# A change to a kernel

A Trainium2 kernel in raw Bass. Each change is traced through the code before it is run; then its result is given, and at the end why.

## The inputs

The reference program's inputs, by name, type and shape:

~~~text
L0_attn_x: float32 [8, 512, 256]
L0_attn_w_dq: float32 [192, 256]
L0_attn_w_uq: float32 [256, 192]
L0_attn_w_dkv: float32 [64, 256]
L0_attn_w_uk: float32 [256, 64]
L0_attn_w_uv: float32 [256, 64]
L0_attn_w_qr: float32 [1024, 192]
L0_attn_w_kr: float32 [1024, 256]
L0_attn_w_out: float32 [256, 256]
L0_ffn_gate_weight: float32 [32, 256]
L0_ffn_gate_up_proj: float32 [32, 192, 256]
L0_ffn_down_proj: float32 [32, 256, 96]
L0_ffn_merge_groups: int32 [32]
L0_ffn_dominant_experts: int32 [8]
L0_c: float32 [8, 256]
L0_wmod: float32 [256, 1536]
~~~

## The kernel

This version passes the check below. Parts that the changes do not touch are left out, as marked.

~~~python
from contextlib import ExitStack
import numpy as np
import concourse.bass as bass
from concourse import mybir
ALU = mybir.AluOpType
ACT = mybir.ActivationFunctionType
AX_X = mybir.AxisListType.X
F32 = mybir.dt.float32
F32R = mybir.dt.float32r
BF16 = mybir.dt.bfloat16
I32 = mybir.dt.int32
P = 128
B, S, E = 8, 512, 256
H, HD, RD = 16, 16, 64
HALF = RD // 2
CQ, CKV = 192, 64
HG = 4
NG = H // HG
DK = RD + HD
TT = S // P
EC = E // P
SCALE = float(1.0 / np.sqrt(DK))
EPS = 1e-5
NX, TOPK, G, FI = 32, 8, 8, 96
FT = G * FI // P
NROPE = 2 * P
NQ = NG * NROPE + H * HD
MASK_STEP = 31
assert TOPK == 8
HR = P // HG
CON = NG * P
VW = HD + 1
NPAIR = NG // 2
RING = 7
PROD = 3
ST_JOBS = [[(0, 0, 512, 0)], [(1, 128, 384, 0)], [(2, 256, 256, 0), (3, 384, 128, 256)]]
NST = len(ST_JOBS)
ST_W = [sum(w for _, _, w, _ in job) for job in ST_JOBS]
PT_AT = [0, HG * ST_W[0], 0]
PT_COLS = HG * (ST_W[0] + ST_W[1])
MAX_JOBS = [[(3, 0)], [(2, 0)], [(1, 0), (0, 256)]]
NMAX = len(MAX_JOBS)
DOWN_PIECES = [[(a, min((a // P + 1) * P, (g + 1) * FI) - a)
                for a in sorted({g * FI, (((g + 1) * FI - 1) // P) * P}) if a >= g * FI] for g in range(G)]
FUSE = [(c, at, min(512, NQ - at)) for at in (0, NG * NROPE, 512) for c in range(EC)]
QUADS = {"score": HG, "maxima": HG}
ONE_BANK = ("mod", "gates", "fuse", "turn1", "turn2", "latent", "values", "rope", "kcon", "qcon", "shift",
            "logits", "gate", "up", "turn_w", "weigh", "down", "warm")
WARM = [8, 6, 18, 7]
def steps_of(text):
    out = []
    for token in text.split():
        kind, args = token.split(".")
        out.append((kind, *map(int, args)))
    return out
SETUP_ORDER = """
latent.0 latent_hi.0 latent_lo.0 fuse.1 rope.0000 rotate.0000 rope.0001 rotate.0001 combine.000 kcon.00 kcon_hi.00
kcon_lo.00 rope.0010 rotate.0010 rope.0011 rotate.0011 hi.000 lo.000 combine.001 fuse.2 fuse.3 hi.001 lo.001
rope.0100 rotate.0100 qcon.00 qcon_hi.00 qcon_lo.00 rope.0101 rotate.0101 combine.010 values.00 values_out.00
values.01 values_out.01 kcon.01 kcon_hi.01 kcon_lo.01 hi.010 maxima.000 reduce.000 lo.010 rope.0110 rotate.0110
maxima.001 reduce.001 rope.0111 rotate.0111 combine.011 maxima.002 reduce.002 fuse.4 fuse.5 qcon.01 qcon_hi.01
qcon_lo.01 shift.00 shifted.00 hi.011 lo.011 spread. split_ffn.0 split_ffn.1
"""
BODY_ORDER = """
load_next.1 loads.0 maxima.010 rope.0200 reduce.010 score.000 rotate.0200 rope.0201 exp.000 rotate.0201 maxima.011
rope.0210 clear.000 reduce.011 score.001 rope.0211 exp.001 rotate.0210 combine.020 clear.001 maxima.012 rotate.0211
combine.021 value.000 value.001 reduce.012 score.002 hi.020 shift.01 qcon.02 lo.020 exp.002 kcon.02 qcon_hi.02
clear.002 rope.0300 shifted.01 stats1.1 hi.021 qcon_lo.02 kcon_hi.02 score.010 rotate.0300 pow1.1 value.002 exp.010
rope.0301 kcon_lo.02 score.011 attn_out.00 lo.021 rope.0310 rotate.0301 exp.011 maxima.020 clear.010 value.010
rotate.0310 combine.030 reduce.020 score.012 exp.012 norm1.1 rope.0311 maxima.021 qcon.03 rotate.0311 reduce.021
maxima.022 combine.031 clear.011 qcon_hi.03 kcon.03 hi.030 clear.012 qcon_lo.03 lo.030 hi.031 turn1.10 reduce.022
value.011 turn1.11 kcon_hi.03 modulate1.10 shift.02 kcon_lo.03 shifted.02 lo.031 maxima.030 reduce.030 value.012
modulate1.11 low1.10 score.020 exp.020 score.021 low1.11 clear.020 exp.021 attn_out.01 clear.021 rope.1000
maxima.031 rotate.1000 value.020 reduce.031 maxima.032 reduce.032 value.021 score.022 exp.022 shift.03 shifted.03
rope.1001 score.030 clear.022 value.022 rotate.1001 exp.030 attn_out.02 latent.1 latent_hi.1 latent_lo.1 combine.100
score.031 clear.030 value.030 exp.031 score.032 clear.031 rope.1010 exp.032 clear.032 rope.1011 value.031 value.032
hi.100 lo.100 rotate.1010 rotate.1011 kcon.10 kcon_hi.10 attn_out.03 values.10 rope.1100 combine.101 hi.101 mix.00
mix.01 values.11 rotate.1100 kcon_lo.10 qcon.10 mixed.00 mixed.01 values_out.10 qcon_hi.10 lo.101 qcon_lo.10
maxima.100 stats2.0 reduce.100 values_out.11 maxima.101 rope.1101 rope.1110 pow2.0 norm2.0 turn2.00 reduce.101
turn2.01 rotate.1101 modulate2.00 rope.1111 modulate2.01 qcon.11 qcon_hi.11 rotate.1110 combine.110 low2.00
maxima.102 low2.01 logits.0 rotate.1111 logits_copy.0 qcon_lo.11 gate.00 hi.110 combine.111 turn_l.0 lo.110
reduce.102 turned_l.0 tanh.00 hi.111 gate.01 tanh.01 gate.02 tanh.02 gated.00 up.00 up.01 top.0 shift.10 gate.03
gated.01 gated.02 up.02 ex.0 tanh.03 upped.00 top2.0 gate.04 turn_w.0 wT.0 gated.03 upped.01 up.03 gate.05
shifted.10 wT_lo.0 upped.02 weigh.00 weigh.01 up.04 tanh.04 upped.03 gated.04 weigh.02 tanh.05 gated.05 weighed.00
kcon.11 lo.111 up.05 weighed.01 upped.04 weighed.02 weigh.03 weigh.04 weigh.05 upped.05 weighed.03 weighed.04
kcon_hi.11 weighed.05 down.00 kcon_lo.11 down.01 join.00 join.01 store.0
"""
LAST_ORDER = """
 loads.0 maxima.010 rope.0200 reduce.010 score.000 rotate.0200 rope.0201 exp.000 rotate.0201 maxima.011 rope.0210
clear.000 reduce.011 score.001 rope.0211 exp.001 rotate.0210 combine.020 clear.001 maxima.012 rotate.0211
combine.021 value.000 value.001 reduce.012 score.002 hi.020 shift.01 qcon.02 lo.020 exp.002 kcon.02 qcon_hi.02
clear.002 rope.0300 shifted.01 hi.021 qcon_lo.02 kcon_hi.02 score.010 rotate.0300 value.002 exp.010 rope.0301
kcon_lo.02 score.011 attn_out.00 lo.021 rope.0310 rotate.0301 exp.011 maxima.020 clear.010 value.010 rotate.0310
combine.030 reduce.020 score.012 exp.012 rope.0311 maxima.021 qcon.03 rotate.0311 reduce.021 maxima.022 combine.031
clear.011 qcon_hi.03 kcon.03 hi.030 clear.012 qcon_lo.03 lo.030 hi.031 reduce.022 value.011 kcon_hi.03 shift.02
kcon_lo.03 shifted.02 lo.031 maxima.030 reduce.030 value.012 score.020 exp.020 score.021 clear.020 exp.021
attn_out.01 clear.021 maxima.031 value.020 reduce.031 maxima.032 reduce.032 value.021 score.022 exp.022 shift.03
shifted.03 score.030 clear.022 value.022 exp.030 attn_out.02 score.031 clear.030 value.030 exp.031 score.032
clear.031 exp.032 clear.032 warm.00 value.031 value.032 warm.01 attn_out.03 mix.00 mix.01 warm.02 mixed.00 mixed.01
stats2.0 pow2.0 norm2.0 turn2.00 turn2.01 warm.03 modulate2.00 modulate2.01 low2.00 low2.01 logits.0 logits_copy.0
gate.00 turn_l.0 turned_l.0 tanh.00 gate.01 tanh.01 gate.02 tanh.02 gated.00 up.00 up.01 top.0 gate.03 gated.01
gated.02 up.02 ex.0 tanh.03 upped.00 top2.0 gate.04 turn_w.0 wT.0 gated.03 upped.01 up.03 gate.05 wT_lo.0 upped.02
weigh.00 weigh.01 up.04 tanh.04 upped.03 gated.04 weigh.02 tanh.05 gated.05 weighed.00 up.05 weighed.01 upped.04
weighed.02 weigh.03 weigh.04 weigh.05 upped.05 weighed.03 weighed.04 weighed.05 down.00 down.01 join.00 join.01
store.0
"""
def setup_steps():
    out = [("silu",), ("stats1", 0), ("pow1", 0), ("norm1", 0), ("mod",), ("split_d",), ("split_k",), ("turn1", 0, 0), ("turn1", 0, 1),
           ("gates",), ("modulate1", 0, 0), ("low1", 0, 0), ("modulate1", 0, 1), ("low1", 0, 1), ("fuse", 0), ("split_uv",)]
    return out + steps_of(SETUP_ORDER)
def ring_places(steps):
    place, n = {}, 0
    for s in steps:
        if s[0] in QUADS:
            for h in range(QUADS[s[0]]):
                place[(*s, h)] = n
                n += 1
        elif s[0] in ONE_BANK or (s[0] == "mix" and s[2] == 1):
            place[s] = n
            n += 1
    return place, n
SETUP, FIRST, LAST = setup_steps(), steps_of(BODY_ORDER), steps_of(LAST_ORDER)
PLACES = {}
for _name, _steps in (("setup", SETUP), ("body", FIRST), ("last", LAST)):
    PLACES[_name] = ring_places(_steps)
NSETUP, NBODY = PLACES["setup"][1], PLACES["body"][1]
assert NBODY % RING == 0
class Count:
    def __init__(self, sem, per, by=1):
        self.sem, self.per, self.by = sem, per, by
    def at(self, b, ahead, k):
        return b * (self.per * self.by) + (ahead * self.per + k + 1) * self.by
def block_program(nc, x, wu_t, w_dq, wk_t, wdkv_t, wuk_t, wuv_t, wo_p, gw_t, gup_t, dn_t, groups, chosen,
                  c_t, wmod, cos_t, sin_t, out):
    gates_dram = nc.dram_tensor("gates_scratch", [B, 2 * E], F32, kind="Internal").ap()
    ctx = ExitStack()
    with ctx:
        def sb(name, shape, dt=F32):
            return ctx.enter_context(nc.sbuf_tensor(name, shape, dt))
        def sem(name):
            return ctx.enter_context(nc.semaphore(name))
# ... lines 142 to 148 left out
        wo = sb("wo", [P, NPAIR, E])
# ... lines 150 to 153 left out
        gate_bc = sb("gate_bc", [P, 2 * E])
        ident = sb("ident", [P, P])
        mask_q, mask_k = sb("mask_q", [P, P], BF16), sb("mask_k", [P, P], BF16)
        half_neg = sb("half_neg", [P, TT])
        xn = sb("xn", [P, TT, E])
        xr = sb("xr", [P, TT, E])
        hf = xn[:, :, :].rearrange("p (c t) e -> p c (t e)", c=EC)
        h1_hi, h1_lo = sb("h1_hi", [P, EC, S], F32R), sb("h1_lo", [P, EC, S], F32R)
        h2_hi, h2_lo = sb("h2_hi", [P, EC, S], F32R), sb("h2_lo", [P, EC, S], F32R)
        ckv = sb("ckv", [P, S], F32R)
        vals = sb("vals", [P, TT, 2, H // 2, VW])
        prod = sb("prod", [P, PROD, 2, S])
        rows = sb("rows", [P, 2, 2, 2, 2, S], F32R)
        cont = sb("cont", [P, 2, 4, S], F32R)
        pt = sb("pt", [P, PT_COLS])
        inner = pt[:, 0:FT * S].rearrange("p (k s) -> p k s", k=FT)
        room = sb("room", [P, 4, S])
        turned_out = room[:, 0, :].rearrange("p (n m) -> p n m", m=HR)
        norm_out = room[:, 1, :].rearrange("p (n m) -> p n m", m=HR)
        on = room[:, 2:4, :]
        small = sb("small", [P, 128])
        sum2 = room[:, 1, :].rearrange("p (t e) -> p t e", t=2)
        wT = sb("wT", [P, S], F32R)
        mcol = sb("mcol", [P, TT, P])
        cst = sb("cst", [P, 6])
        keep16, one16, sgn16, rest16, sgn64, rest64 = (cst[:, i:i + 1] for i in range(6))
        stat, mv = small[:, 0:24].rearrange("p (t k) -> p t k", t=TT), small[:, 24:32].rearrange("p (t k) -> p t k", t=TT)
        veps, rstd = small[:, 32:36], small[:, 36:40]
        lg, ex, rest = (room[:, 0, i * TT * NX:(i + 1) * TT * NX].rearrange("p (t n) -> p t n", t=TT) for i in range(3))
        lgT = room[0:NX, 2, :]
        top8 = small[:, 40:72].rearrange("p (t k) -> p t k", t=TT)
        mx, den, rden = small[:, 72:76], small[:, 76:80], small[:, 80:84]
        rsum = small[:, 84:100]
        scT = sb("scT", [P, EC, B])
        ct = sb("ct", [P, EC, B])
# ... lines 189 to 192 left out
        def flat(tile, dims):
            return tile.rearrange(f"{dims} -> {dims[0]} ({dims[2:]})")
        def chunks(area, at, c, n):
            return area[:, at:at + c * n].rearrange("p (c n) -> p c n", c=c)
        xr_flat, room_flat = flat(xr[:, :, :], "p t e"), flat(room[:, :, :], "p a s")
        dn_flat, wdq_st = flat(dn[:, :, :], "p k e"), wo[:, :, :]
        wu_main = dn_flat[:, 0:NQ]
# ... lines 200 to 208 left out
        ring = [ctx.enter_context(nc.psum_tensor(f"ring{i}", [P, 512], F32)) for i in range(RING)]
        av = ctx.enter_context(nc.psum_tensor("av", [P, 512], F32))
        ld_wo, ld_d, ld_mod, ld_q, ld_k, ld_tab, ld_small, ld_ffn, ld_down, ld_idx = (
            sem(n) for n in ("ld_wo", "ld_d", "ld_mod", "ld_q", "ld_k", "ld_tab", "ld_small", "ld_ffn", "ld_down", "ld_idx"))
        x_loaded = Count(sem("x_loaded"), 1, 16)
        res_loaded = Count(sem("res_loaded"), 1, 16)
        gate_loaded = Count(sem("gate_loaded"), 1, 16)
# ... lines 216 to 223 left out
        normed = [Count(sem(f"normed{i}"), 1) for i in (1, 2)]
        lo_ready = [Count(sem(f"h{i}_lo_ready"), EC) for i in (1, 2)]
        latent_ready = Count(sem("latent_ready"), 1)
        rotated = Count(sem("rotated"), 4 * NG)
        k_ready = Count(sem("k_ready"), NG)
        q_lo = Count(sem("q_lo"), NG)
        max_read = Count(sem("max_read"), NG * NMAX * HG)
        shifted = Count(sem("shifted"), NG)
        av_read = Count(sem("av_read"), NG)
        sums_inverted = Count(sem("sums_inverted"), NG)
        normalised = Count(sem("normalised"), NG)
        pair_ready = Count(sem("pair_ready"), NPAIR)
        mix_gated = Count(sem("mix_gated"), 2)
        mix_added = Count(sem("mix_added"), 2)
        logits_copied, logits_turned = Count(sem("logits_copied"), 1), Count(sem("logits_turned"), 1)
        logits_read = Count(sem("logits_read"), 1)
        row_max = Count(sem("row_max"), 1)
        logits_shifted = Count(sem("logits_shifted"), 1)
        top_found = Count(sem("top_found"), 1)
        top_removed = Count(sem("top_removed"), 1)
        top_summed = Count(sem("top_summed"), 1)
        sum_inverted = Count(sem("sum_inverted"), 1)
        top_kept = Count(sem("top_kept"), 1)
        weights_ready = Count(sem("weights_ready"), 1)
        wT_lo_ready = Count(sem("wT_lo_ready"), 1)
# ... lines 249 to 278 left out
        N_SMALL = 7
        def full_value(b, part, place):
            if part == "setup":
                return place + 1
            return b * NBODY + (NSETUP + place + 1)
        def bank(part, place):
            return ring[(place if part == "setup" else NSETUP + place) % RING]
        def wait_full(e, b, part, step):
            place = PLACES[part][0][step]
            e.wait_ge(full_sem, full_value(b, part, place))
            return bank(part, place)
        def wait(e, count, b, ahead, k):
            v = count.at(b, ahead, k)
            if not isinstance(v, int) or v > 0:
                e.wait_ge(count.sem, v)
        def wait_alone(e, count, b, ahead, k):
            wait(e, count, b, ahead, k)
            e.sem_inc(waits_passed, 1)
        def reader(step):
            kind, ahead = step[0], step[1] if len(step) > 1 else 0
            return {
                "turn1": lambda: (turned[0], ahead, step[2]),
                "turn2": lambda: (turned[1], ahead, step[2]),
                "latent": lambda: (latent_ready, ahead, 0),
                "values": lambda: (vals_ready, ahead, step[2]),
                "rope": lambda: (rotated, ahead, 4 * step[2] + 2 * step[3] + step[4]),
                "kcon": lambda: (k_ready, ahead, step[2]),
                "qcon": lambda: (q_lo, ahead, step[2]),
                "score": lambda: (exp_ready, ahead, (step[2] * NST + step[3]) * HG + step[4]),
                "maxima": lambda: (max_read, ahead, (step[2] * NMAX + step[3]) * HG + step[4]),
                "shift": lambda: (shifted, ahead, step[2]),
                "mix": lambda: (mix_gated, ahead, step[2]),
                "logits": lambda: (logits_copied, ahead, 0),
                "gate": lambda: (gate_used, ahead, step[2]),
                "up": lambda: (up_used, ahead, step[2]),
                "turn_w": lambda: (wT_lo_ready, ahead, 0),
                "weigh": lambda: (inner_ready, ahead, step[2]),
                "down": lambda: (down_gated, ahead, step[2]),
            }[kind]()
        ORDER = {part: sorted(PLACES[part][0], key=PLACES[part][0].get) for part in PLACES}
        SETUP_READ = {("mod",): (mod_read, 1), ("gates",): (gates_read, 1),
                      **{("fuse", i): (fuse_read, i + 1) for i in range(len(FUSE))}}
        def last_use(b, part, step):
            place = PLACES[part][0][step]
# ... lines 323 to 325 left out
            elif part == "setup":
                prev = None
            elif isinstance(b, int) and b == 0:
                prev, shift = ORDER["setup"][back], 0
            else:
                prev, shift = ORDER["body"][back], -1
            if prev is not None and prev[0] == "warm":
# ... lines 333 to 337 left out
        def wait_latest(e, b, wanted):
            latest = {}
            for count, ahead, k in wanted:
                name = id(count)
                if name not in latest or (ahead, k) > latest[name][1:]:
                    latest[name] = (count, ahead, k)
            for count, ahead, k in latest.values():
                wait(e, count, b, ahead, k)
        def take_banks(e, b, part, steps, also=()):
            used = [last_use(b, part, step) for step in steps]
            for u in used:
                if u in SETUP_READ:
                    e.wait_ge(*SETUP_READ[u])
            wait_latest(e, b, [u for u in used if u is not None and u not in SETUP_READ] + list(also))
            return [bank(part, PLACES[part][0][step]) for step in steps]
        def take_bank(e, b, part, step, also=()):
            return take_banks(e, b, part, [step], also)[0]
        def heads_free(e, b, part, ahead, g):
            if part != "setup":
                wait_full(e, b, part, ("score", 0, ahead * NG + g - 2, NST - 1, HG - 1))
        def parts(program):
            def run(e):
                program(e, 0, "setup", SETUP)
                program(e, 0, "body", FIRST)
                with e.Fori(1, B - 1) as b:
                    program(e, b, "body", FIRST)
                program(e, B - 1, "last", LAST)
            return run
        block = ctx.enter_context(nc.Block())
        @block.sync
        def _(sp):
            def x_rows(b, ahead):
                return x[bass.ds(b + ahead, 1), :, :].rearrange("o (t p) e -> p (o t) e", p=P)
            sp.dma_start(idx_sb[:, :], chosen).then_inc(ld_idx, 16)
            sp.dma_start(ct[:, :, :], c_t.rearrange("(c p) b -> p c b", p=P)).then_inc(ld_mod, 16)
            sp.dma_start(wmod_st, wmod.rearrange("(c p) n -> p c n", p=P)).then_inc(ld_mod, 16)
            sp.dma_start(xn[:, :, :], x_rows(0, 0)).then_inc(x_loaded.sem, 16)
            sp.dma_start(wd_st, wdkv_t.rearrange("(c p) n -> p c n", p=P)).then_inc(ld_d, 16)
            for c in range(EC):
# ... lines 377 to 400 left out
            sp.wait_ge(fuse_read, len(FUSE))
            sp.dma_start(wo[:, :, :], wo_p.rearrange("g p e -> p g e")).then_inc(ld_wo, 16)
            for g in range(G):
                for row, n in DOWN_PIECES[g]:
# ... lines 405 to 411 left out
            def program(sp, b, part, steps):
                for step in steps:
                    kind, ahead = step[0], step[1] if len(step) > 1 else 0
                    if kind == "loads":
                        wait_alone(sp, stored, b, ahead - 1, 0)
                        wait_alone(sp, down_gated, b, ahead - 1, 1)
                        sp.dma_start(xr[:, :, :], x_rows(b, ahead)).then_inc(res_loaded.sem, 16)
                        sp.dma_start(gate_bc[:, :], gates_dram[bass.ds(b + ahead, 1), :].broadcast_to([P, 2 * E]))\
                          .then_inc(gate_loaded.sem, 16)
                    elif kind == "load_next":
                        if isinstance(b, int) and b == 0:
                            wait_alone(sp, lo_ready[0], b, 0, 1)
                        else:
                            wait_alone(sp, lo_ready[1], b, -1, 1)
                        sp.dma_start(xn[:, :, :], x_rows(b, ahead)).then_inc(x_loaded.sem, 16)
                    elif kind == "store":
                        wait_alone(sp, down_added, b, ahead, 1)
                        sp.dma_start(out[bass.ds(b + ahead, 1), :, :].rearrange("o (t p) e -> p (o t) e", p=P),
                                     xr[:, :, :]).then_inc(stored.sem, 16)
            parts(program)(sp)
            sp.wait_ge(stored.sem, 16 * B)
        @block.gpsimd
        def _(pool):
            pool.memset(ident[:, :], 0.0).then_inc(pool_setup, 1)
            pool.memset(mask_st[:, 0, :], 2.0 ** MASK_STEP)
            pool.memset(mask_st[:, 1, :], 0.0).then_inc(pool_setup, 1)
            pool.memset(half_neg[:, :], -0.5)
            pool.memset(mcol[:, :, :], 0.0)
            pool.memset(vals[:, :, :, :, HD:VW], 1.0)
            pool.wait_ge(pool_setup, 2)
            pool.affine_select(out=ident[:, :], in_=ident[:, :], compare_op=ALU.not_equal, fill=1.0, base=0,
                               pattern=[[-1, P]], channel_multiplier=1).then_inc(pool_setup, 1)
            pool.wait_ge(pool_setup, 3)
            pool.sem_inc(consts_ready, 1)
            fine = mask_st.rearrange("p a (n i) -> p a n i", i=P // HR)
            pool.affine_select(out=fine[:, 0, :, :], in_=fine[:, 0, :, :], compare_op=ALU.is_ge, fill=0.0, base=0,
                               pattern=[[-1, HR], [0, P // HR]], channel_multiplier=1)
            pool.iota(gnum, pattern=[[1, G]], base=0,
                      channel_multiplier=0, allow_small_or_imprecise_dtypes=True).then_inc(pool_setup, 1)
            pool.wait_ge(pool_setup, 4)
            for i in range(P // HR):
                for side, fill in ((0, 2.0 ** (-MASK_STEP * i)), (1, -(2.0 ** (MASK_STEP * i)))):
# ... lines 454 to 456 left out
            def program(pool, b, part, steps):
                for step in steps:
                    kind, ahead = step[0], step[1] if len(step) > 1 else 0
                    if kind in ("pow1", "pow2"):
                        i = int(kind[-1]) - 1
                        wait(pool, var_ready[i], b, ahead, 0)
                        pool.tensor_tensor(rstd, veps, half_neg[:, :], ALU.pow).then_inc(rstd_ready[i].sem, 1)
                    elif kind == "combine":
                        g, t = step[2:]
                        s = 4 * g + 2 * t
                        one, two = prod[:, s % PROD, :, :], prod[:, (s + 1) % PROD, :, :]
                        wait(pool, rotated, b, ahead, s + 1)
                        pool.tensor_tensor(two[:, 1, :], one[:, 0, :], two[:, 1, :], ALU.subtract)
                        pool.tensor_tensor(two[:, 0, :], two[:, 0, :], one[:, 1, :], ALU.add).then_inc(combined.sem, 1)
                    elif kind == "lo":
                        g, t = step[2:]
                        par, two = g % 2, prod[:, (4 * g + 2 * t + 1) % PROD, :, :]
                        wait(pool, rope_hi, b, ahead, 2 * g + t)
                        pool.tensor_tensor(rows[:, par, t, 1, :, :], two, rows[:, par, t, 0, :, :].bitcast(F32), ALU.subtract)\
                            .then_inc(rope_lo.sem, 1)
                    elif kind == "clear":
                        g, n = step[2:]
                        w = ST_W[n]
                        wait_alone(pool, exp_ready, b, ahead, (g * NST + n) * HG + HG - 1)
                        own = pt[:, PT_AT[n]:PT_AT[n] + HG * w].rearrange("p (h q) -> p h q", h=HG)
                        for _, _, _, at in ST_JOBS[n]:
                            diagonal = own[:, :, at:at + P]
                            last = pool.affine_select(out=diagonal, in_=diagonal, compare_op=ALU.is_ge, fill=0.0, base=0,
                                                      pattern=[[0, HG], [1, P]], channel_multiplier=-1)
                        last.then_inc(cleared.sem, 1)
            parts(program)(pool)
        @block.scalar
        def _(sc):
            def program(sc, b, part, steps):
                for step in steps:
                    kind, ahead = step[0], step[1] if len(step) > 1 else 0
                    if kind == "silu":
                        sc.wait_ge(ld_mod, 32)
                        sc.activation(scT[:, :, :], ct[:, :, :], ACT.Tanh, scale=0.5).then_inc(tanh_c_ready, 1)
                    elif kind == "split_d":
# ... lines 497 to 502 left out
                        sc.activation(wd_hi[:, :, :].rearrange("p c (r n) -> p c r n", r=2),
                                      wd_st.unsqueeze(2).broadcast_to([P, EC, 2, CKV]), ACT.Copy).then_inc(keys_hi_ready, 1)
                    elif kind == "split_k":
                        sc.wait_ge(ld_k, 16 * EC)
# ... lines 507 to 559 left out
                    elif kind == "values_out":
                        i = step[2]
                        wait(sc, value_added, b, ahead - 1, NG * NST - 1)
                        ps = wait_full(sc, b, part, ("values", ahead, i))
                        sc.activation(vals[:, 2 * i:2 * i + 2, :, :, 0:HD].rearrange("p t a k d -> p t (a k) d"),
                                      ps[:, :].rearrange("p (t k d) -> p t k d", t=2, d=HD), ACT.Copy)\
# ... lines 566 to 572 left out
                    elif kind == "kcon_hi":
                        g = step[2]
                        heads_free(sc, b, part, ahead, g)
                        ps = wait_full(sc, b, part, ("kcon", ahead, g))
                        sc.activation(cont[:, g % 2, 1, :], ps[:, :], ACT.Identity, scale=keep16, bias=one16)
                        sc.activation(cont[:, g % 2, 0, :], ps[:, :], ACT.Copy, scale=sgn16).then_inc(k_scaled.sem, 1)
# ... lines 579 to 601 left out
                    elif kind == "tanh":
                        k = step[2]
                        if k == 0:
                            wait(sc, value_added, b, ahead, NG * NST - 1)
                        ps = wait_full(sc, b, part, ("gate", ahead, k))
                        sc.activation(inner[:, k, :], ps[:, :], ACT.Tanh, scale=0.5).then_inc(tanh_ready.sem, 1)
            parts(program)(sc)
        @block.vector
        def _(ve):
            chained = [0]
            def chain(instruction):
                chained[0] += 1
                instruction.then_inc(setup_chain, 1)
                ve.wait_ge(setup_chain, chained[0])
# ... lines 616 to 630 left out
            def program(ve, b, part, steps):
                for step in steps:
                    kind, ahead = step[0], step[1] if len(step) > 1 else 0
                    if kind == "silu":
                        ve.wait_ge(tanh_c_ready, 1)
                        chain(ve.scalar_tensor_tensor(scT[:, :, :], scT[:, :, :], 1.0, ct[:, :, :], ALU.add, ALU.mult))
                        ve.tensor_scalar(scT[:, :, :], scT[:, :, :], 0.5, None, ALU.mult).then_inc(silu_ready, 1)
                    elif kind == "split_d":
                        ve.wait_ge(keys_hi_ready, 1)
# ... lines 640 to 668 left out
                    elif kind == "gates":
# ... lines 670 to 677 left out
                        ve.scalar_tensor_tensor(gates, gates, -1.0, gates_abs,
                                                ALU.add, ALU.mult).then_inc(gates_ready, 1)
                    elif kind == "spread":
                        ve.wait_ge(ld_small, 16 * N_SMALL)
# ... lines 682 to 707 left out
                    elif kind in ("stats1", "stats2"):
# ... lines 709 to 718 left out
                        wait(ve, aggregated[i], b, ahead, 0)
                        ve.tensor_scalar(veps, mv[:, :, 1], EPS, None, ALU.add).then_inc(var_ready[i].sem, 1)
                    elif kind in ("norm1", "norm2"):
                        i = int(kind[-1]) - 1
# ... lines 723 to 728 left out
                    elif kind in ("low1", "low2"):
# ... lines 730 to 732 left out
                        ve.tensor_tensor(lo[:, c, :], hf[:, c, :], hi[:, c, :].bitcast(F32), ALU.subtract)\
                          .then_inc(lo_ready[i].sem, 1)
                    elif kind == "latent_lo":
                        ps = bank(part, PLACES[part][0][("latent", ahead)])
# ... lines 737 to 739 left out
                    elif kind == "rotate":
# ... lines 741 to 745 left out
                        prev, back = (s - PROD, 0) if s >= PROD else (4 * NG - 1 - (4 * NG - 1 - s) % PROD, -1)
                        wait(ve, rope_lo if prev % 2 else combined, b, ahead + back, prev // 2)
                        ps = wait_full(ve, b, part, ("rope", ahead, g, t, half))
                        ve.tensor_tensor(prod[:, s % PROD, :, :], ps[:, :].unsqueeze(1).broadcast_to([P, 2, S]),
                                         table[:, :, :], ALU.mult).then_inc(rotated.sem, 1)
                    elif kind == "kcon_lo":
                        g = step[2]
                        ps = bank(part, PLACES[part][0][("kcon", ahead, g)])
                        wait(ve, k_scaled, b, ahead, g)
                        ve.scalar_tensor_tensor(cont[:, g % 2, 0, :], ps[:, :], rest16, cont[:, g % 2, 0, :].bitcast(F32),
                                                ALU.mult, ALU.add).then_inc(k_ready.sem, 1)
                    elif kind == "qcon_lo":
                        g = step[2]
# ... lines 759 to 774 left out
                    elif kind == "shifted":
# ... lines 776 to 779 left out
                        ve.scalar_tensor_tensor(lo, lo.bitcast(F32), keep16, ps[:, :], ALU.mult, ALU.subtract)\
                          .then_inc(shifted.sem, 1)
                    elif kind == "attn_out":
                        g = step[2]
                        wait_alone(ve, normalised, b, ahead, g - 1)
# ... lines 785 to 788 left out
                        wait(ve, av_read, b, ahead, g)
                        ve.reciprocal(rsum, turned_out[:, :, HD]).then_inc(sums_inverted.sem, 1)
                        wait(ve, sums_inverted, b, ahead, g)
                        at = (g % 2) * HD
                        ve.tensor_tensor(norm_out[:, :, at:at + HD], turned_out[:, :, 0:HD],
                                         rsum.unsqueeze(2).broadcast_to([P, S // HR, HD]), ALU.mult).then_inc(normalised.sem, 1)
                        if g % 2:
                            wait(ve, normalised, b, ahead, g)
                            ve.transpose(on[:, g // 2, :], room[:, 1, :]).then_inc(pair_ready.sem, 1)
                    elif kind == "mixed":
                        i = step[2]
                        if i == 0:
                            wait(ve, gate_loaded, b, ahead, 0)
                            wait(ve, res_loaded, b, ahead, 0)
                            wait(ve, pair_ready, b, ahead, NPAIR - 1)
                            wait(ve, mix_filled, b, ahead, 0)
                            ps = av
                        else:
                            ps = wait_full(ve, b, part, ("mix", ahead, i))
                        gate = gate_bc[:, 0:E].unsqueeze(1).broadcast_to([P, 2, E])
                        ve.tensor_tensor(sum2[:, :, :], ps[:, :].rearrange("p (t e) -> p t e", t=2), gate, ALU.mult)\
                          .then_inc(mix_gated.sem, 1)
                        wait(ve, mix_gated, b, ahead, i)
                        ve.tensor_tensor(xr[:, 2 * i:2 * i + 2, :], xr[:, 2 * i:2 * i + 2, :], sum2[:, :, :], ALU.add)\
                          .then_inc(mix_added.sem, 1)
                        wait_alone(ve, mix_added, b, ahead, i)
                        for t in (2 * i, 2 * i + 1):
                            last = ve.bn_stats(stat[:, t, :], xr[:, t, :])
                        if i == 1:
                            last.then_inc(stats_read[1].sem, 1)
                    elif kind == "turned_l":
                        wait(ve, logits_turned, b, ahead, 0)
                        ve.tensor_copy(lg, av[:, 0:TT * NX].rearrange("p (t n) -> p t n", t=TT)).then_inc(logits_read.sem, 1)
                    elif kind == "top":
                        bc = lambda v: v.unsqueeze(2).broadcast_to([P, TT, NX])
                        wait(ve, logits_read, b, ahead, 0)
                        ve.reduce_max(mx, lg, AX_X).then_inc(row_max.sem, 1)
                        wait(ve, row_max, b, ahead, 0)
                        ve.tensor_tensor(lg, lg, bc(mx), ALU.subtract).then_inc(logits_shifted.sem, 1)
                    elif kind == "top2":
                        bc = lambda v: v.unsqueeze(2).broadcast_to([P, TT, NX])
                        wait_alone(ve, top_exp, b, ahead, 0)
                        for t in range(TT):
# ... lines 832 to 865 left out
                    elif kind == "weighed":
# ... lines 867 to 869 left out
                        act = inner[:, k, :]
                        ve.tensor_tensor(act, act, ps[:, :], ALU.mult).then_inc(inner_ready.sem, 1)
                    elif kind == "join":
                        i = step[2]
# ... lines 874 to 883 left out
        def _(pe):
            def three(ps, whi, wlo, xhi, xlo, ready=lambda c: None):
                for c in range(EC):
                    ready(c)
                    pe.matmul(ps, wlo(c), xhi(c), start=c == 0, stop=False)
                    pe.matmul(ps, whi(c), xlo(c), start=False, stop=False)
                    last = pe.matmul(ps, whi(c), xhi(c), start=False, stop=c == EC - 1)
                return last
            def columns(hi, lo, c0, n):
                return (lambda c: hi[:, c, c0:c0 + n]), (lambda c: lo[:, c, c0:c0 + n])
            rows1 = (lambda c: h1_hi[:, c, :]), (lambda c: h1_lo[:, c, :])
            rows2 = (lambda c: h2_hi[:, c, :]), (lambda c: h2_lo[:, c, :])
            def heads_of(g, k_part, q_part):
                par = g % 2
                k = cont[:, par, k_part, :] if isinstance(k_part, int) else rows[:, par, 0, k_part[0], k_part[1], :]
                q = cont[:, par, q_part, :] if isinstance(q_part, int) else rows[:, par, 1, q_part[0], q_part[1], :]
                return k, q
            SCORE_PARTS = [((0, 0), (0, 0)), ((0, 1), (0, 1)), (0, 2), ((1, 0), (0, 0)), ((1, 1), (0, 1)),
                           ((0, 0), (1, 0)), ((0, 1), (1, 1)), (1, 3)]
            MAX_PARTS = SCORE_PARTS[0:3]
            def program(pe, b, part, steps):
                for step in steps:
# ... lines 906 to 944 left out
                    elif kind == "latent":
# ... lines 946 to 948 left out
                        three(ps[:, :], *columns(wd_hi, wd_lo, 0, 2 * CKV), *rows1,
                              ready=lambda c: wait(pe, lo_ready[0], b, ahead, c)).then_inc(full_sem, 1)
                    elif kind == "rope":
                        g, t, half = step[2:]
# ... lines 953 to 957 left out
                        three(ps[:, :], *columns(hi, lo, g * NROPE + half * P, P), *rows1,
                              ready=lambda c: first and wait(pe, lo_ready[0], b, ahead, c)).then_inc(full_sem, 1)
                    elif kind == "kcon":
                        g = step[2]
# ... lines 962 to 967 left out
                    elif kind == "qcon":
                        g = step[2]
                        if part == "setup":
                            pe.wait_ge(fuse_read, len(FUSE) if g else 2 * EC)
                        ps = take_bank(pe, b, part, step)
                        three(ps[:, :], *columns(wq_hi, wq_lo, NG * NROPE + g * P, P), *rows1).then_inc(full_sem, 1)
# ... lines 974 to 1017 left out
                    elif kind == "score":
# ... lines 1019 to 1023 left out
                        for p, parts_of in enumerate(SCORE_PARTS):
                            k, q = heads_of(g, *parts_of)
                            for j, q0, w, at in ST_JOBS[n]:
                                done = p == len(SCORE_PARTS) - 1 and at == ST_JOBS[n][-1][3]
                                for h in range(HG):
# ... lines 1029 to 1031 left out
                                    last = pe.matmul(places[h][:, at:at + w], k[head, j * P:(j + 1) * P], q[head, q0:q0 + w],
                                                     start=p == 0 and at == 0, stop=done, skip_group_check=True)
                                    if done:
                                        last.then_inc(full_sem, 1)
                    elif kind == "value":
                        g, n = step[2:]
                        if n == 0:
                            if g > 0:
                                wait(pe, av_read, b, ahead, g - 1)
                            else:
                                wait(pe, logits_read, b, ahead - 1, 0)
                                wait(pe, vals_ready, b, ahead, 1)
                        wait(pe, cleared, b, ahead, g * NST + n)
                        for j, q0, w, at in ST_JOBS[n]:
                            for h in range(HG):
                                own = PT_AT[n] + h * ST_W[n] + at
                                last = pe.matmul(av[HR * h:HR * h + VW, q0:q0 + w], vals[:, j, g % 2, (g // 2) * HG + h, :],
                                                 pt[:, own:own + w], start=j == 0, stop=j == TT - 1, skip_group_check=True)
                        last.then_inc(value_added.sem, 1)
                    elif kind == "mix":
                        i = step[2]
                        if isinstance(b, int) and b == 0 and i == 0:
                            pe.wait_ge(ld_wo, 16)
                        if i == 0:
                            wait(pe, pair_ready, b, ahead, NPAIR - 1)
                        ps = take_bank(pe, b, part, step) if i else av
                        for t in range(2):
                            tok = (2 * i + t) * P
                            for pair in range(NPAIR):
                                last = pe.matmul(ps[:, t * E:(t + 1) * E], on[:, pair, tok:tok + P], wo[:, pair, :],
                                                 start=pair == 0, stop=pair == NPAIR - 1)
                        last.then_inc(full_sem if i else mix_filled.sem, 1)
                    elif kind == "warm":
                        ps = take_bank(pe, b, part, step)
                        for _ in range(WARM[step[2]]):
                            last = pe.matmul(ps[:, :], gu_hi[:, 0, 0:P], wq_hi[:, 0, 0:S], start=True, stop=True)
                        last.then_inc(full_sem, 1)
                    elif kind == "logits":
                        ps = take_bank(pe, b, part, step)
                        three(ps[0:NX, :], *columns(gw_hi, gw_lo, 0, NX), *rows2,
                              ready=lambda c: wait(pe, lo_ready[1], b, ahead, c)).then_inc(full_sem, 1)
                    elif kind == "turn_l":
                        wait_alone(pe, logits_copied, b, ahead, 0)
                        wait_alone(pe, mix_gated, b, ahead, 0)
                        for t in range(TT):
                            last = pe.transpose(av[:, t * NX:(t + 1) * NX], lgT[:, t * P:(t + 1) * P], ident[0:NX, 0:NX])
                        last.then_inc(logits_turned.sem, 1)
                    elif kind in ("gate", "up"):
                        k = step[2]
                        if isinstance(b, int) and b == 0 and k == 0:
                            pe.wait_ge(ffn_split, EC)
                        ps = take_bank(pe, b, part, step, [(lo_ready[1], ahead, EC - 1)] if k == 0 else ())
                        at = (kind == "up") * G * FI + k * P
                        three(ps[:, :], *columns(gu_hi, gu_lo, at, P), *rows2).then_inc(full_sem, 1)
                    elif kind == "turn_w":
                        wait(pe, weights_ready, b, ahead, 0)
# ... lines 1088 to 1091 left out
                    elif kind == "weigh":
                        k = step[2]
                        wait(pe, wT_lo_ready, b, ahead, 0)
                        if isinstance(b, int) and b == 0 and k == 0:
                            pe.wait_ge(spread_ready, 1)
                        ps = take_bank(pe, b, part, step)
# ... lines 1098 to 1112 left out
_OUT = (B, S, E)
def kernel(L0_attn_x, L0_attn_w_dq, L0_attn_w_uq, L0_attn_w_dkv, L0_attn_w_uk, L0_attn_w_uv, L0_attn_w_qr,
# ... lines 1115 to 1118 left out
    def rope_rows(w):
        w = np.asarray(w)
        return w.reshape(NG, HG, 2, HALF, w.shape[1]).transpose(0, 2, 3, 1, 4).reshape(NG * NROPE, w.shape[1])
    def content_rows(w):
        w = np.asarray(w)
        return w.reshape(NG, HG, HD, w.shape[1]).transpose(0, 2, 1, 3).reshape(H * HD, w.shape[1])
    inv_freq = (1.0 / 10000.0 ** (np.arange(0, RD, 2, dtype=np.float32) / np.float32(RD))).astype(np.float32)
    angle = inv_freq[:, None] * np.arange(S, dtype=np.float32)[None, :]
    wo = np.asarray(L0_attn_w_out).T.reshape(NPAIR, 2, HG, HD, E).transpose(0, 2, 1, 3, 4)
# ... lines 1128 to 1149 left out
    for name, a in data.items():
        a = np.ascontiguousarray(a)
        arrays[f"{name}_dram"] = a
        args.append(nc.dram_tensor(f"{name}_dram", a.shape, mybir.dt.from_np(a.dtype), kind="ExternalInput").ap())
    out = nc.dram_tensor("out_dram", _OUT, F32, kind="ExternalOutput").ap()
# ... lines 1155 to 1158 left out
~~~

## The check

Each version is built for the chip and then run in the instruction-level simulator with its race detector on. The run must end, and the outputs must be finite and agree with the reference within bounds. A version can fail by a data race, a semaphore race, a deadlock, NaN or inf, wrong values, a read of memory that it has not written, or a refusal by the build. The simulator fills memory that was never written with NaN and refuses most reads of bytes that still belong to an earlier tile. The race detector takes semaphore waits and drains, with what follows from them, as order. Queue order serves between TensorE's matmuls and transposes, except in the row-tile case below; on another engine it does not order a compute instruction's write after an earlier compute instruction's read, whatever the distance. It also counts as data races, when nothing orders them, two engines on one PSUM bank and 32-partition quadrant, reads included; two matmuls from different row tiles of one tiling mode into one bank and quadrant; and two Pool instructions in which different Q7 cores both read or both write the same 16 partitions, the cores being counted from each operand's start partition. A wait on an engine's compute instruction covers its earlier compute instructions. Most reads of SBUF or PSUM bytes last written under another tensor's name are refused, padding included.

## Change 1, to the kernel above

~~~diff
--- before.py
+++ after.py
@@ -96,7 +96,7 @@
 kcon_lo.03 shifted.02 lo.031 maxima.030 reduce.030 value.012 score.020 exp.020 score.021 clear.020 exp.021
 attn_out.01 clear.021 maxima.031 value.020 reduce.031 maxima.032 reduce.032 value.021 score.022 exp.022 shift.03
 shifted.03 score.030 clear.022 value.022 exp.030 attn_out.02 score.031 clear.030 value.030 exp.031 score.032
-clear.031 exp.032 clear.032 warm.00 value.031 value.032 warm.01 attn_out.03 mix.00 mix.01 warm.02 mixed.00 mixed.01
+clear.031 exp.032 clear.032 warm.00 value.031 value.032 warm.01 attn_out.03 wofold.0 mix.00 mix.01 warm.02 mixed.00 mixed.01
 stats2.0 pow2.0 norm2.0 turn2.00 turn2.01 warm.03 modulate2.00 modulate2.01 low2.00 low2.01 logits.0 logits_copy.0
 gate.00 turn_l.0 turned_l.0 tanh.00 gate.01 tanh.01 gate.02 tanh.02 gated.00 up.00 up.01 top.0 gate.03 gated.01
 gated.02 up.02 ex.0 tanh.03 upped.00 top2.0 gate.04 turn_w.0 wT.0 gated.03 upped.01 up.03 gate.05 wT_lo.0 upped.02
@@ -173,6 +173,7 @@
         on = room[:, 2:4, :]
         small = sb("small", [P, 128])
         sum2 = room[:, 1, :].rearrange("p (t e) -> p t e", t=2)
+        wo_gated = xn[:, 0:NPAIR, :]
         wT = sb("wT", [P, S], F32R)
         mcol = sb("mcol", [P, TT, P])
         cst = sb("cst", [P, 6])
@@ -233,7 +234,7 @@
         sums_inverted = Count(sem("sums_inverted"), NG)
         normalised = Count(sem("normalised"), NG)
         pair_ready = Count(sem("pair_ready"), NPAIR)
-        mix_gated = Count(sem("mix_gated"), 2)
+        wo_ready = Count(sem("wo_ready"), 1)
         mix_added = Count(sem("mix_added"), 2)
         logits_copied, logits_turned = Count(sem("logits_copied"), 1), Count(sem("logits_turned"), 1)
         logits_read = Count(sem("logits_read"), 1)
@@ -307,7 +308,7 @@
                 "score": lambda: (exp_ready, ahead, (step[2] * NST + step[3]) * HG + step[4]),
                 "maxima": lambda: (max_read, ahead, (step[2] * NMAX + step[3]) * HG + step[4]),
                 "shift": lambda: (shifted, ahead, step[2]),
-                "mix": lambda: (mix_gated, ahead, step[2]),
+                "mix": lambda: (mix_added, ahead, step[2]),
                 "logits": lambda: (logits_copied, ahead, 0),
                 "gate": lambda: (gate_used, ahead, step[2]),
                 "up": lambda: (up_used, ahead, step[2]),
@@ -474,6 +475,16 @@
                         wait(pool, rope_hi, b, ahead, 2 * g + t)
                         pool.tensor_tensor(rows[:, par, t, 1, :, :], two, rows[:, par, t, 0, :, :].bitcast(F32), ALU.subtract)\
                             .then_inc(rope_lo.sem, 1)
+                    elif kind == "wofold":
+                        if isinstance(b, int) and b == 0:
+                            pool.wait_ge(ld_wo, 16)
+                        wait(pool, gate_loaded, b, ahead, 0)
+                        if part == "last":
+                            wait_alone(pool, lo_ready[1], b, ahead - 1, EC - 1)
+                        else:
+                            wait_alone(pool, lo_ready[0], b, ahead + 1, EC - 1)
+                        pool.tensor_tensor(wo_gated, wo[:, :, :], gate_bc[:, 0:E].unsqueeze(1).broadcast_to([P, NPAIR, E]),
+                                           ALU.mult).then_inc(wo_ready.sem, 1)
                     elif kind == "clear":
                         g, n = step[2:]
                         w = ST_W[n]
@@ -798,19 +809,14 @@
                     elif kind == "mixed":
                         i = step[2]
                         if i == 0:
-                            wait(ve, gate_loaded, b, ahead, 0)
                             wait(ve, res_loaded, b, ahead, 0)
                             wait(ve, pair_ready, b, ahead, NPAIR - 1)
                             wait(ve, mix_filled, b, ahead, 0)
                             ps = av
                         else:
                             ps = wait_full(ve, b, part, ("mix", ahead, i))
-                        gate = gate_bc[:, 0:E].unsqueeze(1).broadcast_to([P, 2, E])
-                        ve.tensor_tensor(sum2[:, :, :], ps[:, :].rearrange("p (t e) -> p t e", t=2), gate, ALU.mult)\
-                          .then_inc(mix_gated.sem, 1)
-                        wait(ve, mix_gated, b, ahead, i)
-                        ve.tensor_tensor(xr[:, 2 * i:2 * i + 2, :], xr[:, 2 * i:2 * i + 2, :], sum2[:, :, :], ALU.add)\
-                          .then_inc(mix_added.sem, 1)
+                        ve.tensor_tensor(xr[:, 2 * i:2 * i + 2, :], xr[:, 2 * i:2 * i + 2, :],
+                                         ps[:, :].rearrange("p (t e) -> p t e", t=2), ALU.add).then_inc(mix_added.sem, 1)
                         wait_alone(ve, mix_added, b, ahead, i)
                         for t in (2 * i, 2 * i + 1):
                             last = ve.bn_stats(stat[:, t, :], xr[:, t, :])
@@ -1050,15 +1056,14 @@
                         last.then_inc(value_added.sem, 1)
                     elif kind == "mix":
                         i = step[2]
-                        if isinstance(b, int) and b == 0 and i == 0:
-                            pe.wait_ge(ld_wo, 16)
                         if i == 0:
+                            wait(pe, wo_ready, b, ahead, 0)
                             wait(pe, pair_ready, b, ahead, NPAIR - 1)
                         ps = take_bank(pe, b, part, step) if i else av
                         for t in range(2):
                             tok = (2 * i + t) * P
                             for pair in range(NPAIR):
-                                last = pe.matmul(ps[:, t * E:(t + 1) * E], on[:, pair, tok:tok + P], wo[:, pair, :],
+                                last = pe.matmul(ps[:, t * E:(t + 1) * E], on[:, pair, tok:tok + P], wo_gated[:, pair, :],
                                                  start=pair == 0, stop=pair == NPAIR - 1)
                         last.then_inc(full_sem if i else mix_filled.sem, 1)
                     elif kind == "warm":
@@ -1072,7 +1077,7 @@
                               ready=lambda c: wait(pe, lo_ready[1], b, ahead, c)).then_inc(full_sem, 1)
                     elif kind == "turn_l":
                         wait_alone(pe, logits_copied, b, ahead, 0)
-                        wait_alone(pe, mix_gated, b, ahead, 0)
+                        wait_alone(pe, mix_added, b, ahead, 0)
                         for t in range(TT):
                             last = pe.transpose(av[:, t * NX:(t + 1) * NX], lgT[:, t * P:(t + 1) * P], ident[0:NX, 0:NX])
                         last.then_inc(logits_turned.sem, 1)
~~~

### Trace

1. The diff hunk by hunk:
- Order text: adds the token `wofold.0` between `attn_out.03` and `mix.00`, in the lines starting at 96.
- Names: `wo_gated = xn[:, 0:NPAIR, :]`, a view of `xn` of 2 x 256 fp32 per partition (2048 bytes), no new allocation.
- Counts: `mix_gated` goes, `wo_ready = Count(sem("wo_ready"), 1)` comes, so the semaphore total is unchanged.
- `reader`: a bank used by `mix` is now released by `mix_added`.
- Pool: new `wofold` branch, waiting on `ld_wo`, `gate_loaded` and `lo_ready`, then writing `wo_gated` and incrementing `wo_ready`.
- Vector `mixed`: the gate multiply, the `gate_loaded` wait and the `mix_gated` wait go; one add reads PSUM and `xr`.
- TensorE `mix`: the `ld_wo` wait goes, `wait(pe, wo_ready, b, ahead, 0)` comes, and the moving operand becomes `wo_gated`.
- TensorE `turn_l`: waits on `mix_added` instead of `mix_gated`.

2. Order text. Which string holds the changed line? The context lines are `kcon_lo.03 shifted.02 lo.031 maxima.030 reduce.030 value.012 score.020 exp.020 score.021 clear.020 exp.021` and `clear.031 exp.032 clear.032 warm.00 value.031 value.032 warm.01`. The `warm` tokens occur only in `LAST_ORDER`, so the token enters `LAST_ORDER`. In `BODY_ORDER` the matching stretch reads `attn_out.03 values.10 rope.1100 combine.101 hi.101 mix.00` and is not in the diff. `steps_of("wofold.0")` gives `("wofold", 0)`, which parses properly, with `ahead` = 0.

3. Is `wofold` put into the body by another printed line? `SETUP, FIRST, LAST = setup_steps(), steps_of(BODY_ORDER), steps_of(LAST_ORDER)` is the only source of steps. `setup_steps` adds only setup kinds. `parts` runs `program(e, 0, "body", FIRST)`, then `FIRST` for b = 1 to 6, then `program(e, B - 1, "last", LAST)`. So Pool meets `wofold` once, at b = 7. The branch has an `else` arm waiting on `lo_ready[0]` one block ahead, meant for a body part, but no body step reaches it.

4. Ring numbering. `ONE_BANK` and `QUADS` do not hold `wofold`, so places do not move, and `assert NBODY % RING == 0` sees the same number. The bank choice of every step is unchanged.

5. The view and its operands. `wo` is `[P, NPAIR, E]` = `[128, 2, 256]` fp32; `gate_bc[:, 0:E].unsqueeze(1).broadcast_to([P, NPAIR, E])` has the same shape; the output is `xn[:, 0:2, :]`, also `[128, 2, 256]`. All three are in SBUF, so the Trainium skill's PSUM page, which keeps GpSimd away from PSUM, raises nothing here. The name underneath is `xn`, which the loads write under the same tensor.

6. TensorE at b = 0, body. The steps before `mix.00` are unchanged by the diff. At `mix.00`, `if i == 0:` leads to `wait(pe, wo_ready, b, ahead, 0)`. `Count.at(0, 0, 0)` = 0 * 1 + (0 + 0 + 1) * 1 = 1, and since 1 > 0 the helper emits `wait_ge(wo_ready, 1)`. The only increment printed is `.then_inc(wo_ready.sem, 1)` in Pool's `wofold`. The semaphore is 0 there.

7. Can Pool reach its last part while TensorE stands at that wait? Pool's body steps after `combine.101` are `lo.101`, then `pow2.0`. The latter does `wait(pool, var_ready[i], b, ahead, 0)` with i = 1, b = 0, value 1. `var_ready[1]` is raised in Vector's `stats2.0`, by `ve.tensor_scalar(veps, mv[:, :, 1], EPS, None, ALU.add)`. Vector reaches `stats2.0` after `mixed.00`.

8. Vector at `mixed.00`, b = 0: `wait(ve, mix_filled, b, ahead, 0)` asks for 1. `mix_filled` is raised by `last.then_inc(full_sem if i else mix_filled.sem, 1)` at the end of TensorE's `mix.00`, which is behind the wait of step 6. The cycle is TensorE on Pool, Pool on Vector, Vector on TensorE. Moreover, Pool's needed step lies seven blocks later: `combine.110` alone wants `rotated` at 16 + 6 = 22, which needs `rope.1101`, after both mixes on TensorE.

9. Could an engine outside the cycle free it? ScalarE and SP never increment `wo_ready`. SP's `store.0` wants `down_added` from this same block, and its next `loads` wants `stored`. Neither goes on.

10. Does some changed access run before TensorE stops? `wo_gated` is neither written nor read before then. The new add in `mixed` comes after its `mix_filled` wait. `turn_l` comes after the mix. A bank reuse governed by `mix_added` needs a finished `mix.01`; in block 0 before `mix.00` the banks trace back to setup or earlier body uses, and those readers are unchanged. Part of `last_use` is left out, but its bank-to-step mapping is not altered by the diff.

11. The remaining counts, for completeness. `mix_added` has per = 2 with one increment per i, the same totals as `mix_gated`, so `turn_l` asks 1 at b = 0, after the first add has read `av`; that closes the reuse of `av`. The Vector add has one PSUM input and one SBUF input, which stays within the Trainium skill's PSUM rule of at most one tensor input from PSUM for VectorE.

12. The last part by numbers. `lo_ready[1].at(7, -1, 1)` = 14 + (-2 + 1 + 1) = 14, met after seven blocks. `wo_ready.at(7, 0, 0)` = 8, yet only one `wofold` ever runs, so the total would be 1. The last block could not pass its mix either, even if the earlier ones did.

13. Weighing. No printed line makes the build refuse an operand, and no new access runs before the stop. The wait of step 6 is unsatisfiable on every schedule, in the first block, and precedes any value or race question about `wo_gated`. The forecast is a hang at `mix.00` of block 0.

Verdict before the run: it deadlocks (chance of passing: 2 in 100).

### Result

The version deadlocked.

~~~text
DeadlockException: Deadlock detected!
simulate(): machine quiescent with 14 timeline(s) still parked — deadlock:
  Core 0: DVE waits for PE, PE waits for PL, PL waits for DVE.
  The program has branches, so an instruction said to be still to come may never run.
  Core 0: DVE is stuck at I-1788 (TensorTensor, kernel.py:818): mix_filled (Sem117) is 0 and must be >= 1. PE I-4007 (Matmult, kernel.py:1066) would add 1, but comes 4 instructions after I-4003, where PE is stuck; 2 more instructions would add to it.
  Core 0: PE is stuck at I-4003 (EventSemaphore, just befo
~~~

## Trying a fix

Steps 2, 3 and 6 found it: `BODY_ORDER` lacks `wofold.0`. PE's I-4003 is step 6's `wo_ready` wait; Vector's I-1788, wanting `mix_filled` 1 at 0, is step 8; "PL waits for DVE" is step 7. The body needs one fold before each `mix.00`. The message is cut at I-4003.

~~~diff
--- before.py
+++ after.py
@@ -75,5 +75,5 @@
 rope.1001 score.030 clear.022 value.022 rotate.1001 exp.030 attn_out.02 latent.1 latent_hi.1 latent_lo.1 combine.100
 score.031 clear.030 value.030 exp.031 score.032 clear.031 rope.1010 exp.032 clear.032 rope.1011 value.031 value.032
-hi.100 lo.100 rotate.1010 rotate.1011 kcon.10 kcon_hi.10 attn_out.03 values.10 rope.1100 combine.101 hi.101 mix.00
+hi.100 lo.100 rotate.1010 rotate.1011 kcon.10 kcon_hi.10 attn_out.03 wofold.0 values.10 rope.1100 combine.101 hi.101 mix.00
 mix.01 values.11 rotate.1100 kcon_lo.10 qcon.10 mixed.00 mixed.01 values_out.10 qcon_hi.10 lo.101 qcon_lo.10
 maxima.100 stats2.0 reduce.100 values_out.11 maxima.101 rope.1101 rope.1110 pow2.0 norm2.0 turn2.00 reduce.101
~~~

Seven body folds and one last fold give `wo_ready` b + 1 before each mix. The body fold asks `lo_ready[0]` for 2b + 4, reached by the earlier `low1.11`, so `xn` is free. `norm2.0` likely rewrites `xn` only after Vector has seen `mix.01` full. Ring places stay. The risk is a hidden use of `xn`, or a hidden dependence on the removed waits; both look small. Chance of passing: 88 in 100.

The patched version passed the check.

The run confirms that one `wofold.0` in `BODY_ORDER` lets every block pass its mix; the patched version was not run on a chip. It cures the fault and keeps the whole change. It gives up a little freedom: `combine.101` queues behind the fold on Pool. Other places between `low1.11` and `mix.00` would likely do. That `norm2.0` rewrites `xn` late was a guess at left-out lines; the pass agrees with it but does not prove it.

## Why change 1 failed

The rule comes from the code's `wait_ge`: a wait for a count ends only if enough increments can be reached without passing that wait. Before the change `mix` waited for no fold: TensorE waited on `ld_wo`, which a load raises, and Vector applied the gate itself after its `gate_loaded` wait. A chip would be harmed too: the Trainium skill's page on debugging hangs lists an unsatisfiable semaphore wait as a usual cause. Not run on a chip.

The trace in hindsight. The forecast was right, and by the real cause. Steps 2 and 3 decided it; steps 6 to 8 carried it to the cycle that the message names, and all five hold. The recounted values hold as well: `wo_ready` 1 at b = 0 and 8 at b = 7, `rotated` 22 for `combine.110`, `lo_ready[1]` 14. The shortage in step 12, one increment against 8, is the same omission, and the patched version has eight. Step 10 rested partly on the left-out lines of `last_use`, and said so. The failing run settles that TensorE's waits before `mix.00`, and Vector's before its `mix_filled` wait, were met; Pool's exact stopping place stays open.

To carry over. When a change adds a producing step to a schedule kept as several order lists, check for every block, list by list, that enough increments to reach the value waited for can run without any engine first passing that wait. The producer may stand in an earlier list, or after the consumer in the text when it is on another engine, as long as nothing in front of it depends on the consumer.
